# A change to a kernel

A Trainium2 kernel in raw Bass. Each change is traced through the code before it is run; then its result is given, and at the end why.

## The inputs

From the reference program:

~~~python
kernel_name = 'mk_seq_preln_d2_jaxref_r4_bf4af1'
~~~

The reference program's inputs, by name, type and shape:

~~~text
L0_attn_x: float32 [8, 512, 256]
L0_attn_W_in: float32 [256, 1024]
L0_attn_conv_k: float32 [4, 256, 512]
L0_attn_conv_b: float32 [512]
L0_attn_W_x: float32 [512, 96]
L0_attn_W_dt: float32 [64, 512]
L0_attn_b_dt: float32 [512]
L0_attn_A_log: float32 [512, 16]
L0_attn_D: float32 [512]
L0_attn_W_out: float32 [512, 256]
L0_ffn_ln1_w: float32 [256]
L0_ffn_ln1_b: float32 [256]
L0_ffn_ln2_w: float32 [256]
L0_ffn_ln2_b: float32 [256]
L0_ffn_conv_w: float32 [256, 1, 3]
L0_ffn_attn_w: float32 [256, 768]
L0_ffn_proj_w: float32 [256, 256]
L0_ffn_router_w: float32 [256, 4]
L0_ffn_expert_wv: float32 [4, 256, 2048]
L0_ffn_expert_proj: float32 [4, 1024, 256]
L1_attn_W_in: float32 [256, 1024]
L1_attn_conv_w: float32 [512, 1, 4]
L1_attn_ln_gamma: float32 [512]
L1_attn_ln_beta: float32 [512]
L1_attn_W_xproj: float32 [512, 33]
L1_attn_A_param: float32 [512, 16]
L1_attn_D: float32 [512]
L1_attn_W_out: float32 [512, 256]
L1_ffn_Wg: float32 [16, 256]
L1_ffn_bias_corr: float32 [16]
L1_ffn_W1: float32 [16, 128, 256]
L1_ffn_W2: float32 [16, 256, 128]
L1_ffn_Ws1: float32 [256, 256]
L1_ffn_Ws2: float32 [256, 256]
~~~

## The kernel

This version passes the check below. Parts that the changes do not touch are left out, as marked.

~~~python
from contextlib import ExitStack
import numpy as np
import concourse.bass as bass
from concourse import mybir
from concourse.alu_op_type import AluOpType as ALU
F32 = mybir.dt.float32
BF16 = mybir.dt.bfloat16
I32 = mybir.dt.int32
ACT = mybir.ActivationFunctionType
AX = mybir.AxisListType
NB = 8
T = 512
C = 256
LN_EXP = "natural_log_exp_and_others"
FLAT = "p a b -> p (a b)"
# ... lines 16 to 20 left out
        self.t, self.at, self.end = tensor, start, end
    def take(self, shape, dt=F32, parts=128):
        n = int(np.prod(shape))
        w = n if dt == F32 else (n + 1) // 2
        a = self.t[0:parts, self.at:self.at + w]
        self.at += w
        assert self.at <= self.end, (self.at, self.end)
        if dt != F32:
            a = a.bitcast(dt)
        if len(shape) == 2:
            a = a.rearrange("p (a b) -> p a b", b=shape[1])
        elif len(shape) == 3:
            a = a.rearrange("p (a b c) -> p a b c", b=shape[1], c=shape[2])
        return a
class Own:
    def __init__(self, sem):
        self.sem, self.n = sem, 0
    def tick(self):
        self.n += 1
        return self.sem, 1
    def now(self):
        return self.sem, self.n
class Turns:
    def __init__(self, bufs, sems, before=None):
        self.bufs, self.sems, self.n = bufs, sems, len(bufs)
        self.before = before or [0] * len(bufs)
# ... lines 47 to 54 left out
        self.sems, self.n, self.before = sems, len(sems), before
# ... lines 56 to 61 left out
class Machine:
    def __init__(self, nc, st, d, out_dram):
        self.nc, self.st, self.d, self.out = nc, st, d, out_dram
        NF = 53248 - 512
        self.Z = st.enter_context(nc.sbuf_tensor("Z", [128, NF], F32))
        PS = st.enter_context(nc.psum_tensor("PS", [128, 8, 512], F32))
        self.PS = PS
        self.banks = [PS[:, i, :] for i in range(8)]
        self.LO, self.MID, self.HI = 8960, 8960 + 8192, NF
        self.X = Arena(self.Z, 0, NF).take([32, 256])
        con = Arena(self.Z, 8192, 8192 + 768)
        self.ident = con.take([128])
        self.identb = con.take([128], BF16)
        self.maskb = con.take([128], BF16)
        self.vec = {}
        self.vv = con.take([NV])
        at = 0
        for nm, n in VECS:
            self.vec[nm] = self.vv[:, at:at + n]
            at += n
        self.eps5 = con.take([1])
        self.one = con.take([1])
        self.tri = con.take([16, 16])
        self.posy = con.take([32]).bitcast(I32)
        self.R2 = Arena(self.Z, 8960, 8960 + 8192).take([32, 256])
        self.at, self.kept = None, {0: [], 1: []}
        self.own = {n: Own(self.sem(f"own_{n}")) for n in ("dve", "act", "pool")}
        self.stage = self.sem("stage_done")
        self.con = self.sem("d_con")
        self.setup = self.sem("setup")
        self.x_first, self.x_rest = self.sem("d_x_first"), self.sem("d_x_rest")
        self.bank_free = [self.sem(f"bank_free{i}") for i in range(4)]
        self.free_n = [0] * 4
        self.d_out = self.sem("d_out")
        self.land = [self.sem(f"d_land{i}") for i in range(8)]
# ... lines 97 to 99 left out
    def sem(self, name):
        if self.at is None:
            return self.st.enter_context(self.nc.semaphore(name))
        kept = self.kept[self.at % 2]
        if self.taken == len(kept):
            kept.append(self.st.enter_context(self.nc.semaphore(name)))
        self.taken += 1
        return kept[self.taken - 1]
    def lasting(self, name):
        return self.st.enter_context(self.nc.semaphore(name))
    def begin(self, n):
        self.at, self.taken = n, 0
    def load_con(self, e):
        e.dma_start(self.ident, self.d["ident"]).then_inc(self.con, 16)
        e.dma_start(self.vv, self.d["vecs"]).then_inc(self.con, 16)
        e.dma_start(self.tri, self.d["tri"].rearrange("p (a b) -> p a b", b=16)).then_inc(self.con, 16)
    def load_x(self, e, b):
        xin = self.d["L0_attn_x"].rearrange("b (i p) c -> b p i c", p=128)
        e.dma_start(self.X[:, 4 * b:4 * b + 4, :], xin[b]).then_inc(self.x_rest if b else self.x_first, 16)
    def ring(self, bufs, uses, at=0):
        n = len(bufs)
        before = self.free_n[at:at + n]
# ... lines 122 to 125 left out
        before = self.land_n[at:at + n]
# ... lines 127 to 132 left out
    def clear(self, e, n):
        for sem in self.kept[n % 2]:
            e.sem_clear(sem)
# ... lines 136 to 138 left out
        ins = e.bn_stats(s6[:, i, :], src(i))
# ... lines 140 to 142 left out
        ins = e.bn_aggr(mv[:, i, :], s6[:, i, :])
# ... lines 144 to 152 left out
        ins = e.tensor_scalar(dst(i), src(i), mv[:, i, 0:1], r[:, i:i + 1], ALU.subtract, ALU.mult)
# ... lines 154 to 156 left out
class StageA:
    def __init__(self, m):
# ... lines 159 to 169 left out
        self.rest = ar.take([3, 512])
        self.n_tm = self.rest[:, 0:2, :].rearrange("p a (b c) -> p (a b) c", c=256)
        self.dbc = self.rest[0:96, 2, :]
# ... lines 173 to 200 left out
        self.d_B = [m.sem(f"a_d_B{i}") for i in range(2)]
        self.s = {n: m.sem("a_" + n) for n in (
# ... lines 203 to 217 left out
        if step[0] in ("conv", "step") and step[1] == 0:
# ... lines 219 to 245 left out
    START = PREP[:4] + (
# ... lines 247 to 252 left out
        (22, ("stepped", 2), ("cliph", 0), ("duh", 0), ("fill", 0, 0), ("drive", 0, 0), ("lift", 3)),
        (23, ("stepped", 3), ("softh", 1), ("cliph", 1), ("duh", 1), ("fill", 0, 1), ("drive", 0, 1)), (24, ("lifted", 1), ("lifted", 2), ("lifted", 3)))
# ... lines 255 to 261 left out
    def order(self):
        K, out = 16 * NB, [("win",), ("won",)]
        first = min(at for at, *_ in self.PREP)
        for h in range(first - 32, 2 * K + 32):
# ... lines 266 to 269 left out
            pieces = [(what, y, *rest) for y in range(NB - 1) for at, *steps in self.END if at == h - 32 * (y + 1)
                      for what, *rest in steps]
            pieces += [(what, *rest) if what in ("fill", "drive") else (what, x, *rest) for x in range(NB) for at, *steps in (self.PREP if x else self.START)
                       if at == h - 32 * (x - 1)
                       for what, *rest in steps]
# ... lines 275 to 285 left out
            if k + 2 in range(1, K):
                out.append(("fill", k + 2, f))
# ... lines 288 to 294 left out
    def walk(self, **do):
        for what, *at in self.steps:
            if what in do:
                do[what](*at)
    def sp(self, e):
# ... lines 300 to 319 left out
        def fill(k, f):
# ... lines 321 to 326 left out
        def recall(b):
# ... lines 328 to 333 left out
            e.dma_start(self.rest, self.sum(16 * b + 14)).then_inc(s["d_recall"], 16)
        self.walk(spill=spill, fill=fill, recall=recall)
    def pe(self, e):
        K = 16 * NB
        m, s, ident = self.m, self.s, self.m.ident
        e.wait_ge(m.con, 48)
# ... lines 340 to 409 left out
        def step(b, c):
            e.wait_ge(*self.over("mix", b))
            e.matmul(bank("step", b, c), self.wdt[:, c * 128:(c + 1) * 128], self.dbc[0:64, :], start=True,
                     stop=True).then_inc(s["made0"], 1)
# ... lines 414 to 431 left out
        def back(b, c):
# ... lines 433 to 436 left out
            for i in range(4):
                y = self.rest[:, i - 1, c * 128:(c + 1) * 128] if i else self.acc[b % 2][:, c * 128:(c + 1) * 128]
# ... lines 439 to 467 left out
        self.walk(win=win, tap=tap, flip=flip, lift=lift, conv=conv, mix=mix, mixc=mixc, side=side, step=step, turn=turn, back=back, proj=proj,
                  last_back=last_back, last_proj=last_proj)
    def act(self, e):
        K = 16 * NB
        m, s, own, vec = self.m, self.s, self.m.own["act"], self.m.vec
        e.wait_ge(m.con, 48)
# ... lines 474 to 492 left out
        def norm(b):
# ... lines 494 to 499 left out
            for i in range(4):
                ins = e.activation(self.n_tm[:, i, :], m.X[:, 4 * b + i, :], ACT.Identity, bias=self.nb[:, i:i + 1],
# ... lines 502 to 570 left out
        self.walk(won=won, tapped=tapped, rstd=rstd, norm=norm, flipped=flipped, lifted=lifted, conved=conved, silu=silu, siluc=siluc, mixed=mixed, softh=softh,
                  stepped=stepped, soft=soft, drive=drive, turn=turn)
    def dve(self, e):
        K = 16 * NB
        m, s, own, vec = self.m, self.s, self.m.own["dve"], self.m.vec
# ... lines 576 to 578 left out
        e.wait_ge(m.con, 48)
        e.tensor_copy(m.identb, m.ident).then_inc(m.setup, 1)
# ... lines 581 to 589 left out
        def stats(b):
# ... lines 591 to 595 left out
            dve_stats(e, own, lambda i: m.X[:, 4 * b + i, :], self.sb).then_inc(s["moments"], 1)
# ... lines 597 to 669 left out
        def back_to_x(b, j):
            o, over, before = self.bank("proj", b, j)
            e.wait_ge(*self.made("proj", b, j))
            xx = m.X[:, 4 * b + 2 * j:4 * b + 2 * j + 2, :].rearrange(FLAT)
            e.tensor_tensor(xx, xx, o, ALU.add).then_inc(*over)
# ... lines 675 to 682 left out
        def last_x(j):
            t = 4 * (NB - 1) + 2 * j
            e.wait_ge(s["lproj"], 4)
            e.tensor_tensor(m.X[:, t:t + 2, :], m.X[:, t:t + 2, :], m.PS[:, 4 + 2 * j:6 + 2 * j, 0:256], ALU.add)
        self.walk(won=won, tapped=tapped, stats=stats, minus=minus, sided=sided, clip=clip, cliph=cliph, duh=duh, recur=recur, turn=turn, gate=gate,
                  back_to_x=back_to_x, join=join, last_gate=last_gate, last_x=last_x)
    def pool(self, e):
# ... lines 690 to 695 left out
        def fill(k, f):
# ... lines 697 to 720 left out
        def odd(b):
            e.wait_ge(*self.summed(16 * b + 15))
            e.wait_ge(s["d_recall"], 16 * (b + 1))
            e.dma_start(self.rest, self.sum(16 * b + 15), accum_op=ALU.add).then_inc(s["d_rest_odd"], 16)
        self.walk(du=du, fill=fill, add=add, odd=odd)
class Route:
# ... lines 727 to 787 left out
    def act_steps(self, e):
        m, s, ring, uses, vec = self.m, self.s, self.b.ring, self.b.uses, self.m.vec
        def route(b, p):
# ... lines 791 to 804 left out
            elif p == 5:
                if b < NB - 1:
                    e.wait_ge(self.b.s["pj"], 2 * (b + 1))
# ... lines 808 to 814 left out
        s, own = self.s, self.m.own["dve"]
# ... lines 816 to 820 left out
    def dve_steps(self, e):
        m, s, own, ring, uses = self.m, self.s, self.m.own["dve"], self.b.ring, self.b.uses
        lg, gt, eq, a, ebase = self.lg, self.gt, self.eq, self.rt, self.tab[:, 67:75]
        def route(b, p):
# ... lines 825 to 836 left out
            elif p == 7:
# ... lines 838 to 849 left out
                e.tensor_reduce(o.rearrange(FLAT), gt.rearrange("p a b c -> p (a b) c"), AX.X, ALU.add).then_inc(*own.tick())
# ... lines 851 to 854 left out
            elif p == 9:
# ... lines 856 to 869 left out
                e.tensor_reduce(self.pos[:, 4 * b:4 * b + 4], a, AX.X, ALU.add).then_inc(*own.tick())
# ... lines 871 to 873 left out
    def fill(self, e, i):
# ... lines 875 to 877 left out
    def pool_steps(self, e):
        s = self.s
        def route(b, p):
            if p < 10:
                return
            if p == 10:
                e.wait_ge(s["posi"], b + 1)
                e.wait_ge(s["d_fill"], 16 * self.FILLS)
            c = 4 * b + p - 10
            e.indirect_dma_start(self.rows_n, bass.IndirectOffsetOnAxis(ap=self.posi[:, c:c + 1], axis=0),
                                 self.nt[b][p - 10], None).then_inc(s["d_rows"], 16)
        return route
class StageB:
    LAG = 3
    QUADS = 4 * NB
    PREP = (
        (-12, ("stats",)), (-11, ("rstd",)), (-10, ("norm",)), (-9, ("stats2",)), (-8, ("rstd2",)), (-6, ("norm2",)),
        (-5, ("flip",)), (-4, ("flipped",)), (-3, ("taps", 0)), (-2, ("taps", 1)), (0, ("heads", 0)),
        (1, ("turned", 0)), (2, ("swap", 0)), (3, ("swapped", 0)), (4, ("high", 0)), (5, ("rest", 0)),
        (6, ("middle", 0), ("heads", 1)), (7, ("low", 0), ("turned", 1)), (8, ("swap", 1)), (9, ("swapped", 1)),
        (10, ("high", 1)), (11, ("rest", 1)), (12, ("middle", 1), ("heads", 2)), (13, ("low", 1), ("turned", 2)),
        (14, ("swap", 2)), (15, ("swapped", 2)), (16, ("high", 2)), (17, ("rest", 2)),
        (18, ("middle", 2), ("heads", 3)), (19, ("low", 2), ("turned", 3)), (20, ("swap", 3)), (21, ("swapped", 3)),
        (22, ("high", 3)), (23, ("rest", 3)), (24, ("middle", 3)), (25, ("low", 3)), (32, ("values", 0)),
# ... lines 902 to 904 left out
    def __init__(self, m):
# ... lines 906 to 911 left out
        self.mask = ar.take([512])
# ... lines 913 to 921 left out
        self.pt = [ar.take([512]) for _ in range(8)]
        self.nm = [ar.take([4, 8]) for _ in range(2)]
        self.rest = ar.take([512])
        self.mp = [ar.take([512], BF16, parts=96) for _ in range(2)]
        self.yq = ar.take([512])
        self.rc = ar.take([4, 4])
        self.ys, self.yf = ar.take([4, 128]), ar.take([2, 512])
        self.ubank, self.tbank = m.banks[0:2], m.banks[2:4]
        self.pvb, self.end = m.banks[4], m.banks[5]
        self.route = Route(m, ar, self)
        self.scr = [m.nc.dram_tensor(f"scr{i}", [128, 3, 512], BF16, kind="Internal").ap() for i in range(6)]
        self.d_scr = [m.sem(f"b_d_scr_{w}") for w in "qk"]
        self.d_stack = [[m.sem(f"b_d_stack{w}{i}") for i in range(3)] for w in "qk"]
        self.s = {n: m.sem("b_" + n) for n in (
            "d_w", "d_sel", "ready", "moments", "rstd", "once", "hn", "prod", "hc", "hi", "sub", "mid", "p3",
            "sc", "max", "rows", "mhi", "mrest", "mmid", "mlow", "st", "exp", "pv", "yq", "yb", "ys", "yt", "yf", "pj",
            "end")}
        self.steps = self.order()
        self.uses = {}
        for step in self.steps + [("route", NB - 1, p) for p in range(Route.PIECES)]:
            if step[0] in ("heads", "swap", "values") or step[0] == "route" and step[2] in (6, 8):
                self.uses[step] = len(self.uses)
            elif step[0] == "flip" or step[0] == "route" and step[2] == 4:
# ... lines 945 to 948 left out
        for step in self.uses:
# ... lines 950 to 952 left out
        for b in range(NB - 1):
            self.route.nt[b] = [self.hp[:, i // 2, 2 + 256 * (i % 2):258 + 256 * (i % 2)] for i in range(4)]
            self.route.h2[b] = self.yf
        self.end_use = {}
        for step in self.steps:
            if step[0] in ("rows", "back", "feature", "project"):
                self.end_use[step] = len(self.end_use)
    def order(self):
        L, N = self.LAG, self.QUADS
        out = []
        for n in range(self.PREP[0][0] - 40, 10 * (N + L + 2)):
# ... lines 964 to 972 left out
            out += [("fill", i) for i in range(Route.FILLS) if n == 8 + 11 * i // 4]
            if q % 2 == 0 and 0 < q <= N:
                out.extend([("rows", q // 2 - 1)] if u == 0 else [("rowed", q // 2 - 1, u - 1)] if u < 5 else [])
            if 0 <= q - L < N:
                out.append(("weight", q - L, u))
                if u in (5, 9):
                    out.append(("pv", q - L, u // 6))
            t = q - L - 1
            if 0 <= t < N:
                if u in (1, 2, 4, 5):
                    out.append((("pv", t, 2), ("pved", t), (), ("back", t), ("backed", t))[u - 1])
# ... lines 984 to 988 left out
            for x in range(NB):
                out += [(what, x, *rest) for at, *steps in self.PREP if at == n - 40 * (x - 1) for what, *rest in steps]
# ... lines 991 to 993 left out
    def walk(self, **do):
        for what, *at in self.steps:
            if what in do:
                do[what](*at)
# ... lines 998 to 1009 left out
    def sp(self, e):
# ... lines 1011 to 1014 left out
        e.dma_start(self.mask[:, 384:512], d["mask"]).then_inc(s["d_w"], 16)
        e.dma_start(self.swap, d["swap"]).then_inc(s["d_w"], 16)
        self.route.sp(e)
        for j in range(2):
            e.dma_start(self.pt[j][0:96], d["sel"][:, 512 * j:512 * j + 512]).then_inc(s["d_sel"], 16)
        def low(b, j4):
# ... lines 1021 to 1027 left out
        def load(w):
            if w >= 2 * NB:
                return
            if w >= 3:
                e.wait_ge(s["st"], 20 * (w - 2))
# ... lines 1033 to 1039 left out
        self.walk(low=low, load=load)
    def pe(self, e):
# ... lines 1042 to 1054 left out
        def heads(b, j4):
            if b == 0 and j4 == 0:
                e.wait_ge(s["d_w"], 80)
                e.wait_ge(s["ready"], 1)
# ... lines 1059 to 1078 left out
        def most(q, u):
# ... lines 1080 to 1089 left out
            ins.then_inc(s["sc"], 1)
        def rows(g):
            r = self.end_use["rows", g]
# ... lines 1093 to 1097 left out
            ins.then_inc(s["rows"], 1)
        def weight(q, u):
            n, g = 10 * q + u, q // 2
            if u == 0 and q % 2 == 0:
                e.wait_ge(s["mlow"], g + 1)
            if n >= 2:
                e.wait_ge(s["exp"], n - 1)
            o = self.tbank[n % 2]
            for h, j, at in self.keys_of(u):
                w, h8 = 512 - 128 * j, 4 * (q % 2) + h
                e.matmul(o[:, at:at + w], stack(1, q)[:, h8, j * 128:j * 128 + 128], stack(0, q)[:, h8, j * 128:512],
                         start=True, stop=False)
                e.matmul(o[:, at:at + 128], m.maskb, m.identb, start=False, stop=False)
                ins = e.matmul(o[:, at:at + w], self.sel[:, h8, :], self.mp[g % 2][:, j * 128:512], start=False, stop=True)
            ins.then_inc(s["st"], 1)
        def pv(q, part):
            b = q // 4
            if part == 0:
                if q % 4 == 0:
                    e.wait_ge(*ring.done(self.uses["values", b, 0]))
                    e.wait_ge(*ring.done(self.uses["values", b, 1]))
                if q:
                    e.wait_ge(s["yq"], q)
            units = ((0, 1, 2, 3), (4, 5, 6, 7), (8, 9))[part]
            e.wait_ge(s["exp"], 10 * q + units[-1] + 1)
            for block in ((0,), (1, 3), (2,))[part]:
                for u in units:
                    for h, j, at in self.keys_of(u):
                        if j == block:
                            w = 512 - 128 * j
                            ins = e.matmul(self.pvb[32 * h:32 * h + 32, j * 128:512],
                                           self.vt[b % 2][:, j, 4 * (q % 4) + h, :],
                                           self.pt[(10 * q + u) % 8][:, at:at + w], start=j == 0, stop=j == 2)
            ins.then_inc(s["pv"], 1)
        def back(q):
            r = self.end_use["back", q]
            e.wait_ge(s["yq"], q + 1)
            if r:
                e.wait_ge(s["end"], r)
            for i in range(4):
                ins = e.transpose(self.end[:, i * 128:(i + 1) * 128], self.yq[:, i * 128:(i + 1) * 128], ident)
            ins.then_inc(s["yb"], 1)
        def feature(g):
            r = self.end_use["feature", g]
            e.wait_ge(s["end"], r)
            for i in range(4):
                ins = e.transpose(self.end[:, i * 128:(i + 1) * 128], self.ys[:, i, :], ident)
            ins.then_inc(s["yt"], 1)
        def project(b, j):
            r = self.end_use["project", b, j]
            e.wait_ge(s["end"], r)
            for i in (2 * j, 2 * j + 1):
                for k in range(2):
                    ins = e.matmul(self.end[:, (i % 2) * 256:(i % 2 + 1) * 256], self.yf[:, k, i * 128:(i + 1) * 128],
                                   self.wp[:, k, :], start=k == 0, stop=k == 1)
            ins.then_inc(s["pj"], 1)
        self.walk(flip=flip, heads=heads, swap=swap, values=values, most=most, rows=rows, weight=weight, pv=pv, back=back,
                  feature=feature, project=project, route=self.route.pe_steps(e))
    def act(self, e):
        m, s, ring, own, vec = self.m, self.s, self.ring, self.m.own["act"], self.m.vec
# ... lines 1158 to 1184 left out
        def valued(b, i2):
            r = self.uses["values", b, i2]
            if i2 == 0 and b >= 2:
                e.wait_ge(s["pv"], 12 * (b - 1))
# ... lines 1189 to 1191 left out
        def rowed(g, p):
            r, x = self.end_use["rows", g], self.mp[g % 2]
            if p == 0:
                e.wait_ge(s["rows"], g + 1)
                if g >= 2:
                    e.wait_ge(s["st"], 20 * (g - 1))
                e.activation(x[0:8, :], self.end[0:8, :], ACT.Copy).then_inc(s["mhi"], 1)
            elif p == 2:
                e.wait_ge(s["end"], r + 1)
                e.activation(x[32:40, :], self.rest[32:40, :], ACT.Copy).then_inc(s["mmid"], 1)
        def weight(q, u):
            n = 10 * q + u
            if n == 0:
                e.wait_ge(s["ready"], 2)
            e.wait_ge(s["st"], n + 1)
            if n >= 8:
                q0, u0 = divmod(n - 8, 10)
                e.wait_ge(s["pv"], 3 * q0 + (1 if u0 < 4 else 2 if u0 < 8 else 3))
            e.activation(self.pt[n % 8], self.tbank[n % 2], ACT.Exp).then_inc(s["exp"], 1)
        def pved(q):
            e.wait_ge(s["pv"], 3 * q + 3)
            if q:
                e.wait_ge(s["yb"], q)
            e.activation(self.yq, self.pvb, ACT.Copy).then_inc(s["yq"], 1)
        def featured(g):
            r = self.end_use["feature", g]
            e.wait_ge(s["yt"], g + 1)
            if g % 2 == 0:
                e.wait_ge(s["pj"], g)
            if g % 2 == 0 and g >= 2:
                e.wait_ge(*self.made["route", g // 2 - 1, 6])
            e.activation(self.yf[:, g % 2, :], self.end, ACT.Copy).then_inc(s["end"], 1)
        self.walk(rstd=rstd, rstd2=rstd2, flipped=flipped, high=high, middle=middle, valued=valued, rowed=rowed, weight=weight,
                  pved=pved, featured=featured, route=self.route.act_steps(e))
    def dve(self, e):
        m, s, ring, own = self.m, self.s, self.ring, self.m.own["dve"]
        def consts():
            e.wait_ge(s["d_w"], 80)
            e.memset(self.mask[:, 0:384], 0.0)
            e.tensor_copy(m.maskb, self.mask[:, 384:512]).then_inc(s["ready"], 1)
            self.route.dve(e)
            e.wait_ge(s["d_sel"], 32)
            for j in range(2):
                ins = e.tensor_copy(self.sel[:, 4 * j:4 * j + 4, :].rearrange(FLAT), self.pt[j][0:96])
            ins.then_inc(s["ready"], 1)
        def stats(b):
            dve_stats(e, own, lambda i: m.X[:, 4 * b + i, :], self.sb).then_inc(s["moments"], 1)
        def norm(b):
            e.wait_ge(s["rstd"], 2 * b + 1)
            dve_normalize(e, lambda i: m.X[:, 4 * b + i, :], lambda i: m.R2[:, 4 * b + i, :],
# ... lines 1242 to 1279 left out
        def most(q, u):
            n, g = 10 * q + u, q // 2
            e.wait_ge(s["sc"], n + 1)
            if q % 2 == 0 and u == 0 and g >= 2:
                e.wait_ge(s["rows"], g - 1)
            x, nm = self.ubank[n % 2], self.nm[g % 2]
            if n == 0:
                e.wait_ge(s["ready"], 2)
            for h, i, at in self.parts_of(u):
                w, h8 = (i + 1) * 128, 4 * (q % 2) + h
                ins = e.tensor_tensor_reduce(x[:, at:at + w], x[:, at:at + w], self.mask[:, 512 - w:512], -1.0, 3e38, ALU.add,
                                             ALU.min, nm[:, i, h8:h8 + 1])
            ins.then_inc(s["max"], 1)
        def rowed(g, p):
            x = self.mp[g % 2]
            if p == 1:
                e.wait_ge(s["mhi"], g + 1)
                if g:
                    e.wait_ge(s["mlow"], g)
                e.tensor_tensor(self.rest[32:40, :], self.end[0:8, :], x[0:8, :], ALU.subtract).then_inc(s["end"], 1)
            elif p == 3:
                e.wait_ge(s["mmid"], g + 1)
                e.tensor_tensor(x[64:72, :], self.rest[32:40, :], x[32:40, :], ALU.subtract).then_inc(s["mlow"], 1)
        def backed(q):
            e.wait_ge(s["yb"], q + 1)
# ... lines 1305 to 1307 left out
            if q % 2 == 0 and q:
                e.wait_ge(s["yt"], q // 2)
            o = self.ys[:, :, 64 * (q % 2):64 * (q % 2) + 64].rearrange("p i (h c) -> p i h c", c=16)
            e.tensor_tensor(o, x[:, :, :, 0:16], self.rc.unsqueeze(3).to_broadcast([128, 4, 4, 16]),
                            ALU.mult).then_inc(s["end"], 1)
        def projected(b, j):
            r = self.end_use["project", b, j]
            e.wait_ge(s["pj"], 2 * b + j + 1)
            rr = m.R2[:, 4 * b + 2 * j:4 * b + 2 * j + 2, :].rearrange(FLAT)
            e.tensor_tensor(rr, rr, self.end, ALU.add).then_inc(s["end"], 1)
        self.walk(consts=consts, stats=stats, norm=norm, stats2=stats2, norm2=norm2, taps=taps, turned=turned, swapped=swapped, most=most,
                  rowed=rowed, backed=backed, projected=projected, route=self.route.dve_steps(e))
    def pool(self, e):
# ... lines 1321 to 1326 left out
        def rest(b, j4):
# ... lines 1328 to 1330 left out
            e.tensor_tensor(r, r, p3[:, 0, :], ALU.subtract).then_inc(s["sub"], 1)
        def low(b, j4):
            g = 4 * b + j4
            r, p3 = self.kr[g % 2], self.parts[g % 2]
            e.wait_ge(s["mid"], g + 1)
            e.tensor_tensor(p3[:, 2, :], r, p3[:, 1, :], ALU.subtract).then_inc(s["p3"], 1)
        def fill(i):
            self.route.fill(e, i)
        self.walk(rest=rest, low=low, fill=fill, route=self.route.pool_steps(e))
class StageC:
    NE, NS = 4, 35
    def __init__(self, m, route):
        self.m, self.route = m, route
        NE, NS, posy = self.NE, self.NS, m.posy
        self.posy, self.pos, self.oh, self.run, self.tab = posy, route.pos, route.oh, route.run, route.tab
        ar = Arena(m.Z, m.MID, m.HI - 1380)
        self.wv = ar.take([NE * 4096])
# ... lines 1348 to 1363 left out
        self.s = {n: m.sem("c_" + n) for n in (
            "slot", "posy", "ht", "hs", "up", "silu", "mul", "flp", "fa", "fv", "dn", "y")}
        self.d_cv, self.d_we = m.sem("c_d_cv"), m.sem("c_d_we")
        self.d_rows = [m.sem(f"c_d_rows{i}") for i in range(3)]
        self.d_gr = m.landings(0, 4, NS)
        self.slots = [("head", 0), ("head", 1)]
        for c in range(NS + 1):
            for what, i in (("ups", c), ("rows", c + 4), ("head", c + 2), ("downs", c - 1),
# ... lines 1372 to 1374 left out
    def walk(self, **do):
        for what, at in self.slots:
            if what in do:
                do[what](at)
# ... lines 1379 to 1394 left out
    def pe(self, e):
        m, s, ident = self.m, self.s, self.m.ident
        route = self.route.pe_steps(e)
# ... lines 1398 to 1441 left out
        self.walk(head=head, ups=ups, flips=flips, downs=downs)
    def act(self, e):
        m, s = self.m, self.s
        route = self.route.act_steps(e)
# ... lines 1446 to 1466 left out
        self.walk(ups=ups, flips=flips, downs=downs)
    def dve(self, e):
        m, s, own, vec, tab = self.m, self.s, self.m.own["dve"], self.m.vec, self.tab
        t128, slots, ebase, pcol = tab[:, 0:32], tab[:, 32:67], tab[:, 67:75], tab[:, 75:76]
        route = self.route.dve_steps(e)
# ... lines 1472 to 1480 left out
        e.tensor_reduce(tb[:, 1:5], cmp_[:, :, 0:32], AX.X, ALU.add).then_inc(*own.tick())
# ... lines 1482 to 1485 left out
        for x in range(1, 4):
            ins = e.tensor_scalar(cmp_[:, x, :], slots, tb[:, x:x + 1], None, ALU.is_ge)
# ... lines 1488 to 1515 left out
        e.tensor_reduce(st0[:, 0:32], self.oh, AX.X, ALU.add).then_inc(*own.tick())
# ... lines 1517 to 1529 left out
        def ups(c):
# ... lines 1531 to 1535 left out
            if c % 4 == 3 and c // 4 < NB:
                b = c // 4
                e.tensor_tensor(m.X[:, 4 * b:4 * b + 4, :], m.X[:, 4 * b:4 * b + 4, :], m.R2[:, 4 * b:4 * b + 4, :], ALU.add)
# ... lines 1539 to 1543 left out
        self.walk(head=head, ups=ups, flips=flips)
    def pool(self, e):
        m, s = self.m, self.s
        route = self.route.pool_steps(e)
# ... lines 1548 to 1551 left out
        def rows(c):
# ... lines 1553 to 1556 left out
        for c in range(4):
            rows(c)
        self.walk(rows=rows)
class StageD:
    def __init__(self, m, c):
# ... lines 1562 to 1571 left out
        self.pj = ar.take([4, 33])
# ... lines 1573 to 1584 left out
        self.yf = [ar.take([4, 128]) for _ in range(2)]
# ... lines 1586 to 1589 left out
        for step in self.steps:
# ... lines 1591 to 1594 left out
        self.s = {n: m.sem("d_" + n) for n in (
            "d_w", "d_a", "pads", "an", "consts", "moments", "rstd", "nt", "prod", "conv", "gate", "xc",
            "xn", "bc", "raw", "dl", "sc", "zx", "grow", "floor", "wpick", "sum", "wt", "tw", "yf", "op", "acc")}
    def use(self, *step):
        return self.uses[step]
    PLAN = (
# ... lines 1601 to 1606 left out
        (("xf", 0), ("xf", 1), ("xf", 2), ("xf", 3)), (("xproj",),), (("pj",), ("soft",), ("zx",), ("clip",), ("rep",)),
        (("scalars",),))
    START = (
# ... lines 1610 to 1616 left out
        (("xf", 0), ("xf", 1), ("xf", 2), ("xf", 3), ("xproj",)), (("pj",), ("zx",), ("soft",)),
# ... lines 1618 to 1642 left out
    def walk(self, **do):
        for what, *at in self.steps:
            if what in do:
                do[what](*at)
# ... lines 1647 to 1655 left out
    def pe(self, e):
# ... lines 1657 to 1718 left out
        def turnw(w):
            e.wait_ge(s["wt"], w + 1)
            if w:
                e.wait_ge(s["yf"], w)
# ... lines 1723 to 1725 left out
        def proj(w):
            e.wait_ge(s["yf"], w + 1)
            if w:
                e.wait_ge(s["acc"], w)
            for k in range(4):
                ins = e.matmul(self.ob[:, 0:256], self.yf[w % 2][:, k, :], self.wout[:, k, :], start=k == 0, stop=k == 3)
            ins.then_inc(s["op"], 1)
        self.walk(flip=flip, lift=lift, turnx=turnx, back=back, xproj=xproj, rep=rep, sum=sums, turnw=turnw,
                  proj=proj)
    def act(self, e):
        m, s, ring, own, vec = self.m, self.s, self.ring, self.m.own["act"], self.m.vec
# ... lines 1737 to 1770 left out
        def soft(b):
# ... lines 1772 to 1775 left out
            e.activation(o, self.pj[:, :, 0], ACT.Exp).then_inc(*own.tick())
            e.wait_ge(*own.now())
            e.activation(o, o, ACT.Ln, bias=m.one).then_inc(s["raw"], 1)
        def grow(u):
            b, v = divmod(u, 16)
            i, j = divmod(v, 4)
            e.wait_ge(s["sc"], b + 1)
# ... lines 1783 to 1792 left out
        self.walk(decay=decay, rstd=rstd, flipped=flipped, lifted=lifted, silu=silu, rstd2=rstd2, xf=xf,
                  soft=soft, grow=grow, wout=wout)
    def dve(self, e):
        m, s, ring, own, vec = self.m, self.s, self.ring, self.m.own["dve"], self.m.vec
# ... lines 1797 to 1810 left out
        def stats(b):
# ... lines 1812 to 1815 left out
            dve_stats(e, own, lambda i: m.X[:, 4 * b + i, :], self.sb).then_inc(s["moments"], 1)
# ... lines 1817 to 1847 left out
        def pj(b):
# ... lines 1849 to 1853 left out
            e.tensor_copy(self.pj.rearrange(FLAT), ring.buf(u)[:, 0:132]).then_inc(*ring.over(u))
            e.wait_ge(*ring.done(u))
            e.tensor_tensor(self.src[:, :, 1:17], self.pj[:, :, 1:17], self.pj[:, :, 17:33], ALU.mult).then_inc(s["bc"], 1)
# ... lines 1857 to 1860 left out
        def scalars(b):
# ... lines 1862 to 1867 left out
            e.tensor_copy(self.dl[b % 2].rearrange(FLAT), x[:, :, 0]).then_inc(s["sc"], 1)
# ... lines 1869 to 1875 left out
        def gate(w):
# ... lines 1877 to 1881 left out
            for c in range(4):
                ins = e.scalar_tensor_tensor(self.yf[w % 2][:, c, :], self.tb[:, c * 128:(c + 1) * 128], self.dcol[:, c:c + 1],
                                             self.zx[b % 2][:, c, i * 128:(i + 1) * 128], ALU.add, ALU.mult)
            ins.then_inc(s["yf"], 1)
        def acc(w):
            e.wait_ge(s["op"], w + 1)
            e.tensor_tensor(m.X[:, w, :], m.X[:, w, :], self.ob[:, 0:256], ALU.add).then_inc(s["acc"], 1)
        self.walk(consts=consts, bound=bound, stats=stats, lifted=lifted, taps=taps, stats2=stats2, xn=xn, pj=pj, clip=clip, scalars=scalars,
                  scale=scale, gate=gate, acc=acc)
    def pool(self, e):
        m, s, ring = self.m, self.s, self.ring
        e.memset(self.xp[:, :, 0:3], 0.0).then_inc(s["pads"], 1)
        def fetch(b):
            for i in range(4 * b, 4 * b + 4):
                if i >= 4:
                    e.wait_ge(*self.d_gy.done(i - 4))
                e.indirect_dma_start(m.X[:, i, :], None, self.c.rows_y,
# ... lines 1899 to 1902 left out
        def zx(b):
            e.wait_ge(s["gate"], b + 1)
            if b >= 2:
                e.wait_ge(s["yf"], 4 * (b - 1))
# ... lines 1907 to 1920 left out
        def norm(b):
# ... lines 1922 to 1925 left out
            for i in range(4):
                ins = e.tensor_scalar(self.nt[:, i, :], m.X[:, 4 * b + i, :], mv[:, i, 0:1], r[:, i:i + 1], ALU.subtract, ALU.mult)
            ins.then_inc(s["nt"], 1)
        self.walk(fetch=fetch, zx=zx, scale=scale, norm=norm)
class StageE:
# ... lines 1931 to 1934 left out
    SEQ = (0, 1, 2, 6, 3, 4, 5, 7)
    BEGIN = (0, 2, 4, 6, 10, 16, 22, 28)
# ... lines 1937 to 1940 left out
    def __init__(self, m):
# ... lines 1942 to 1964 left out
        self.yb = [src[:, 4096 * q:4096 * (q + 1)].rearrange("p (i n) -> p i n", n=1024) for q in range(3)]
        self.nt = ar.take([4, 256])
        self.nf = [ar.take([2, 512]) for _ in range(4)]
        self.sc, self.ms, self.gm = ar.take([4, 16]), ar.take([4, 16]), ar.take([16])
# ... lines 1969 to 1997 left out
        self.s = {n: m.sem("e_" + n) for n in (
            "d_w", "ready", "moments", "rstd", "nb", "nt", "prod", "chosen", "ob", "spot", "up", "relu", "hid", "dn", "acc",
            "ends", "flat", "slot", "ht", "hs", "pu", "pr", "pm", "pd", "py", "yadd", "d_fill")}
        self.d_back = [m.sem(f"e_d_back{q}") for q in range(3)]
        self.d_spread = [m.lasting(f"e_d_spread{q}") for q in range(3)]
        self.d_y = [m.lasting(f"e_d_y{q}") for q in range(8)]
        self.d_g = [m.sem(f"e_d_g{q}") for q in range(3)]
        m.sem("e_software")
        self.d_g += [m.sem(f"e_d_g{q}") for q in range(3, self.NG)]
        self.d_e = [m.sem(f"e_d_e{g}") for g in range(4)]
        self.first, self.last = self.order()
        uses, self.uses, self.hid, self.dnx, self.read = 0, {}, {}, {}, {}
        for what, *at in self.first + self.last:
            if what in ("flip", "logits", "places"):
                for kb in range(2 if what == "flip" else 1):
                    self.uses[what, at[0], kb] = uses
                    uses += 1
# ... lines 2015 to 2040 left out
    def order(self):
        first, work = [], self.dense(6)
        start, last = self.BEGIN[self.SEQ.index(6)] + 8, self.BEGIN[-1] + 8
        for h in range(last):
# ... lines 2045 to 2050 left out
            upto = max(0, h - start) * 50 // (last - start)
# ... lines 2052 to 2055 left out
        for n, step in enumerate(self.dense(7)):
            final.append(step)
            if n % 8 == 6 and n // 8 < self.R:
                final.append(("yadd", n // 8))
        return first, final
    def walk(self, steps, do):
        for what, *at in steps:
            if what in do:
                do[what](*at)
# ... lines 2065 to 2073 left out
    def sp(self, e):
# ... lines 2075 to 2100 left out
        for q in range(self.NQ):
# ... lines 2102 to 2106 left out
                self.d_g[q % self.NG], 16)
            if q == 3:
                e.wait_ge(s["acc"], self.u1)
                e.dma_start(out[6], m.X[:, 24:28, :]).then_inc(m.d_out, 16)
        for c in range(self.NS - 8, self.NS):
            e.wait_ge(*self.scattered(c))
        for b in range(self.R):
            if b >= 3:
                e.wait_ge(s["yadd"], b - 2)
            e.dma_start(self.yb[b % 3], m.rows_z[2048 * b:2048 * (b + 1)].rearrange(
                "(i p j) c -> p i (j c)", p=128, j=4)).then_inc(self.d_back[b % 3], 16)
            if b >= 3:
                e.dma_start(out[b - 3], m.X[:, 4 * b - 12:4 * b - 8, :]).then_inc(m.d_out, 16)
        for b in range(self.R - 3, self.R):
            e.wait_ge(s["yadd"], b + 1)
            e.dma_start(out[b], m.X[:, 4 * b:4 * b + 4, :]).then_inc(m.d_out, 16)
        e.wait_ge(s["acc"], len(self.dnx))
        e.dma_start(out[7], m.X[:, 28:32, :]).then_inc(m.d_out, 16)
        e.wait_ge(m.d_out, 16 * NB)
    def loaded(self, q):
        return self.d_g[q % self.NG], 16 * (q // self.NG + 1)
    def scattered(self, c):
        return self.d_y[c % 8], 16 * (c // 8 + 1)
    def pe(self, e):
        m, s, ring, ident = self.m, self.s, self.ring, self.m.ident
        def flip(b):
            e.wait_ge(s["nt"], self.k(b) + 1)
            for kb in range(2):
                o = self.bank(e, "flip", b, kb)
                for i in range(4):
# ... lines 2137 to 2151 left out
        def places(b):
            o = self.bank(e, "places", b, 0)
            if b == 0:
                e.wait_ge(s["ready"], 1)
# ... lines 2156 to 2198 left out
        self.walk(self.first, {"flip": flip, "logits": logits, "places": places, "table": table, "hidden": hidden, "down": down})
# ... lines 2200 to 2234 left out
        self.walk(self.pairs, {"heads": heads, "ups": ups, "downs": downs})
        self.walk(self.last, {"hidden": hidden, "down": down})
    def act(self, e):
        m, s, ring, own = self.m, self.s, self.ring, self.m.own["act"]
# ... lines 2239 to 2242 left out
        def norm(b):
# ... lines 2244 to 2249 left out
            for i in range(4):
                x = m.X[:, 4 * b + i, :]
# ... lines 2252 to 2264 left out
        def sig(b):
# ... lines 2266 to 2269 left out
            e.activation(self.sc.rearrange(FLAT), ring.buf(r)[:, 0:64], ACT.Exp, scale=-1.0).then_inc(*ring.over(r))
# ... lines 2271 to 2290 left out
        self.walk(self.first, {"rstd": rstd, "norm": norm, "flipped": flipped, "sig": sig, "hidden": hidden})
        self.walk(self.pairs, {"ups": ups, "downs": downs})
        self.walk(self.last, {"hidden": hidden})
    def dve(self, e):
        m, s, ring, own = self.m, self.s, self.ring, self.m.own["dve"]
        f3 = "p a b c -> p (a b) c"
        R = self.R
        def step(ins):
            ins.then_inc(*own.tick())
            e.wait_ge(*own.now())
        def constants():
# ... lines 2302 to 2305 left out
            e.tensor_copy(self.run, self.ebase).then_inc(s["ready"], 1)
        def stats(b):
            if self.k(b):
                e.wait_ge(s["nt"], self.k(b))
            dve_stats(e, own, lambda i: m.X[:, 4 * b + i, :], self.sb).then_inc(s["moments"], 1)
# ... lines 2311 to 2316 left out
        def choose(b):
            sc, ms, gv, oh, tmp = self.sc, self.ms, self.gv, self.oh, self.tmp
            scf, gvf = sc.rearrange(FLAT), gv.rearrange(FLAT)
# ... lines 2320 to 2322 left out
            step(e.tensor_tensor(ms, sc, b3(self.bias, 1, [128, 4, 16]), ALU.add))
# ... lines 2324 to 2327 left out
            step(e.tensor_reduce(gvf, self.pair, AX.X, ALU.max))
# ... lines 2329 to 2334 left out
            step(e.tensor_reduce(self.gm, self.gt4.rearrange(f3), AX.X, ALU.add))
# ... lines 2336 to 2346 left out
            step(e.tensor_tensor(tmp4, oh4, sc.unsqueeze(2).to_broadcast([128, 4, 4, 16]), ALU.mult))
            if b < R:
                step(e.tensor_reduce(self.pick, oh.rearrange("p (i j) e -> p i e j", j=4), AX.X, ALU.add))
                e.tensor_copy(self.ohb, self.pick).then_inc(s["ob"], 1)
            step(e.tensor_reduce(self.wj.rearrange(FLAT), tmp, AX.X, ALU.add))
            step(e.tensor_reduce(self.sm, self.wj, AX.X, ALU.add))
# ... lines 2353 to 2360 left out
            e.tensor_reduce(self.cw[b - 6], tmp.rearrange("p (i j) e -> p i e j", j=4), AX.X, ALU.add).then_inc(s["chosen"], 1)
        def spots(b):
# ... lines 2363 to 2369 left out
            step(e.tensor_reduce(self.spotf, self.tmp, AX.X, ALU.add))
            e.tensor_copy(self.spot[b % 3], self.spotf).then_inc(s["spot"], 1)
        def table():
# ... lines 2373 to 2377 left out
            step(e.tensor_reduce(self.tl, self.cmp, AX.X, ALU.add))
            step(e.tensor_tensor_scan(self.pre, self.ones16, self.tl, 0.0, ALU.mult, ALU.add))
            step(e.tensor_scalar(self.c2, self.pre, self.pcol, None, ALU.is_le))
            step(e.tensor_reduce(self.es, self.c2, AX.X, ALU.add))
            step(e.tensor_tensor(self.c3, self.c2, self.tl, ALU.mult))
            step(e.tensor_reduce(self.off, self.c3, AX.X, ALU.add))
# ... lines 2384 to 2392 left out
        def down(b, x, i):
# ... lines 2394 to 2396 left out
            if x == 0:
                xx = m.X[:, 4 * b + 2 * i:4 * b + 2 * i + 2, :].rearrange(FLAT)
                e.tensor_tensor(xx, xx, o, ALU.add).then_inc(s["acc"], 1)
# ... lines 2400 to 2402 left out
            for j in range(2):
                t = 2 * i + j
                xx = m.X[:, 4 * b + t, :]
                ins = e.scalar_tensor_tensor(xx, o[:, j * 256:(j + 1) * 256], self.cw[b - 6][:, t, x - 1:x], xx, ALU.mult,
# ... lines 2407 to 2413 left out
            at = e.value_load(self.slot[0:1, q:q + 1], min_val=0, max_val=15 * 256)
            e.tensor_copy(self.wq[q % 4], self.w1f[:, bass.ds(at, 256)]).then_inc(s["hs"], 1)
        def ups(q):
            e.wait_ge(s["pr"], q + 1)
            if q >= 4:
                e.wait_ge(s["pd"], q - 3)
            e.tensor_tensor(self.hm[q % 4], self.rp[q % 4], self.ub[q % 3], ALU.mult).then_inc(s["pm"], 1)
        def yadd(b):
            e.wait_ge(self.d_back[b % 3], 16 * (b // 3 + 1))
            xx = m.X[:, 4 * b:4 * b + 4, :]
            for j in range(4):
                ins = e.tensor_tensor(xx, xx, self.yb[b % 3][:, :, 256 * j:256 * (j + 1)], ALU.add)
                if j < 3:
                    step(ins)
            ins.then_inc(s["yadd"], 1)
        self.walk(self.first, {"stats": stats, "minus": minus, "choose": choose, "spots": spots, "table": table, "down": down})
        self.walk(self.pairs, {"heads": heads, "ups": ups})
        self.walk(self.last, {"down": down, "yadd": yadd})
    def pool(self, e):
        m, s, own = self.m, self.s, self.m.own["pool"]
        e.wait_ge(s["d_w"], 112)
        def spread(b):
            if b >= 3:
# ... lines 2437 to 2445 left out
        def downs(q):
            e.wait_ge(s["py"], q + 1)
            for c in (2 * q, 2 * q + 1):
                if c >= 8:
                    e.wait_ge(*self.scattered(c - 8))
                e.indirect_dma_start(m.rows_z, bass.IndirectOffsetOnAxis(ap=self.gi[:, q % self.NG, c % 2, 257:258], axis=0),
                                     self.yo[q % 4][:, 256 * (c % 2):256 * (c % 2 + 1)], None).then_inc(self.d_y[c % 8], 16)
        self.walk(self.first, {"spread": spread})
        self.walk(self.pairs, {"downs": downs})
def program(nc, d, out_dram):
    st = ExitStack()
    with st:
        m = Machine(nc, st, d, out_dram)
        stages = []
        for n, stage in enumerate((StageA, StageB, StageC, StageD, StageE)):
            m.begin(n + 1)
            stages.append(stage(m, stages[1].route) if n == 2 else stage(m, stages[2]) if n == 3 else stage(m))
# ... lines 2463 to 2493 left out
def _shape_constants():
# ... lines 2495 to 2497 left out
    mask = np.where(p[None, :] > p[:, None], f(-1e30), f(0)).astype(f)
# ... lines 2499 to 2522 left out
    at = np.arange(96)
# ... lines 2524 to 2526 left out
    return {"tabe": tabe, "dest": dest.astype(np.int32), "pads": pads, "upper": (p[:, None] < p[None, :]).astype(f), "tab": tab, "ident": eye, "mask": mask,
# ... lines 2528 to 2534 left out
def kernel(**inputs):
# ... lines 2536 to 2547 left out
    arrays["rows"] = np.stack([x["L1_attn_ln_gamma"], x["L1_attn_ln_beta"], x["L1_attn_D"]])
# ... lines 2549 to 2565 left out
~~~

## The check

Each version is built for the chip and then run in the instruction-level simulator with its race detector on. The run must end, and the outputs must be finite and agree with the reference within bounds. A version can fail by a data race, a semaphore race, a deadlock, NaN or inf, wrong values, a read of memory that it has not written, or a refusal by the build. The simulator fills memory that was never written with NaN and refuses most reads of bytes that still belong to an earlier tile.

## Change 1, to the kernel above

~~~diff
--- before.py
+++ after.py
@@ -72,7 +72,6 @@
         con = Arena(self.Z, 8192, 8192 + 768)
         self.ident = con.take([128])
         self.identb = con.take([128], BF16)
-        self.maskb = con.take([128], BF16)
         self.vec = {}
         self.vv = con.take([NV])
         at = 0
@@ -934,7 +933,7 @@
         self.d_stack = [[m.sem(f"b_d_stack{w}{i}") for i in range(3)] for w in "qk"]
         self.s = {n: m.sem("b_" + n) for n in (
             "d_w", "d_sel", "ready", "moments", "rstd", "once", "hn", "prod", "hc", "hi", "sub", "mid", "p3",
-            "sc", "max", "rows", "mhi", "mrest", "mmid", "mlow", "st", "exp", "pv", "yq", "yb", "ys", "yt", "yf", "pj",
+            "sc", "max", "rows", "mhi", "mrest", "mmid", "mlow", "st", "exp", "cut", "pv", "yq", "yb", "ys", "yt", "yf", "pj",
             "end")}
         self.steps = self.order()
         self.uses = {}
@@ -1107,7 +1106,6 @@
                 w, h8 = 512 - 128 * j, 4 * (q % 2) + h
                 e.matmul(o[:, at:at + w], stack(1, q)[:, h8, j * 128:j * 128 + 128], stack(0, q)[:, h8, j * 128:512],
                          start=True, stop=False)
-                e.matmul(o[:, at:at + 128], m.maskb, m.identb, start=False, stop=False)
                 ins = e.matmul(o[:, at:at + w], self.sel[:, h8, :], self.mp[g % 2][:, j * 128:512], start=False, stop=True)
             ins.then_inc(s["st"], 1)
         def pv(q, part):
@@ -1119,7 +1117,7 @@
                 if q:
                     e.wait_ge(s["yq"], q)
             units = ((0, 1, 2, 3), (4, 5, 6, 7), (8, 9))[part]
-            e.wait_ge(s["exp"], 10 * q + units[-1] + 1)
+            e.wait_ge(s["cut"], 10 * q + units[-1] + 1)
             for block in ((0,), (1, 3), (2,))[part]:
                 for u in units:
                     for h, j, at in self.keys_of(u):
@@ -1227,8 +1225,7 @@
         m, s, ring, own = self.m, self.s, self.ring, self.m.own["dve"]
         def consts():
             e.wait_ge(s["d_w"], 80)
-            e.memset(self.mask[:, 0:384], 0.0)
-            e.tensor_copy(m.maskb, self.mask[:, 384:512]).then_inc(s["ready"], 1)
+            e.memset(self.mask[:, 0:384], 0.0).then_inc(s["ready"], 1)
             self.route.dve(e)
             e.wait_ge(s["d_sel"], 32)
             for j in range(2):
@@ -1336,7 +1333,18 @@
             e.tensor_tensor(p3[:, 2, :], r, p3[:, 1, :], ALU.subtract).then_inc(s["p3"], 1)
         def fill(i):
             self.route.fill(e, i)
-        self.walk(rest=rest, low=low, fill=fill, route=self.route.pool_steps(e))
+        def weight(q, u):
+            n = 10 * q + u
+            e.wait_ge(s["exp"], n + 1)
+            x = self.pt[n % 8]
+            if u < 4:
+                x = x[:, 0:128]
+                e.affine_select(x, x, [[1, 128]], ALU.is_ge, 0.0, base=0, channel_multiplier=-1).then_inc(s["cut"], 1)
+            else:
+                gap = 384 if u < 8 else 256
+                x = x.rearrange("p (a c) -> p a c", c=128)[:, 0:gap // 128 + 1:gap // 128, :]
+                e.affine_select(x, x, [[0, 2], [1, 128]], ALU.is_ge, 0.0, base=0, channel_multiplier=-1).then_inc(s["cut"], 1)
+        self.walk(rest=rest, low=low, fill=fill, weight=weight, route=self.route.pool_steps(e))
 class StageC:
     NE, NS = 4, 35
     def __init__(self, m, route):
~~~

### Trace

1. The diff, in order.
- `Machine`: `maskb` (128 bf16, 64 words) leaves the `con` arena, so `vv`, `eps5`, `one`, `tri` and `posy` move down 64 words.
- `StageB.s`: a semaphore `cut` is inserted after `exp`.
- PE `weight`: the middle matmul (`m.maskb` against `m.identb`) goes.
- PE `pv`: the wait moves from `exp` to `cut`, with the same count.
- DVE `consts`: the copy to `maskb` goes; the memset of `mask[:, 0:384]` carries `ready`.
- Pool: new `weight(q, u)`, which waits on `exp`, runs `affine_select` in place on `pt[n % 8]` and increments `cut`.

2. The arena. `con` runs from 8192 to 8960. `ident` takes 8192..8320 and `identb` 8320..8384; `vv` now starts at 8384 instead of 8448. Every view comes from `take`, so each keeps its own words and the end only moves down. Start addresses stay multiples of 4 bytes. The printed users of `maskb` were the removed matmul and the removed copy. No space question remains.

3. The semaphores. `sem` hands out `kept[at % 2]` by position, so B (n=2) shares its list with D (n=4). Inserting `cut` moves B's `pv` through `end` one place. `d_scr`, `d_stack`, `d_w` and `d_sel` and the Route's semaphores are created before it and do not move. Could a shifted position swap a DMA semaphore for an engine semaphore inside B? The names after `exp` in the list, where they are used, are all incremented by compute instructions. D's own positions do not change, and only the physical tail grows by at most one. `clear` walks the whole kept list, so `cut` is cleared too. The lines that order the clear are left out.

4. PSUM flags. For each (h, j, at), `start=True, stop=False` is followed by the `sel` matmul with `start=False, stop=True`, over the same `at:at+w`. The first sets the written-bits for the whole w, so the second adds everywhere. In a unit with two blocks the second block's start clears the bank's bits, but the first block's sum is already closed and, as the Trainium skill's PSUM page states, only the bits are cleared, not the data. The accumulation still closes.

5. Direction of the mask. The output has stack(1) (k) on partitions and stack(0) (q) on the free axis, starting at query `j*128`. The old term was the transpose of `mask`, -1e30 where key > query. The new select keeps `0 - p + i >= 0`, that is query i >= key p, and fills 0.0 elsewhere. These are the same elements, with zero after the exponential in place of exp(-1e30) = 0.

6. Which columns hold diagonal blocks? `pv` reads block 0 from units 0..3, blocks 1 and 3 from units 4..7 and block 2 from units 8, 9. The widths are 512, then 384 + 128, then 256 + 256. For u < 4 the select covers 0:128. For u in 4..7, `0:4:3` gives chunks 0 and 3, at columns 0 and 384. For u 8 and 9, `0:3:2` gives chunks 0 and 2, at columns 0 and 256. That matches j=1 at 0 and j=3 at 384, and two j=2 blocks at 0 and 256. `keys_of` is left out, so the order of j=1 before j=3 cannot be confirmed; the widths make the selected layout a consistent one.

7. Is the select legal on Pool? `pt` is fp32 in SBUF with 128 partitions; PSUM is not touched. The AP `[128, 2, 128]` steps 384 or 256 elements along the partition, inside the row of 512. The pattern `[[0, 2], [1, 128]]` has the same free shape. Input and output are the same AP, read and written element for element.

8. The chain on one `pt` slot. n=0: PE gives `st`=1, ACT writes pt[0] and gives `exp`=1, Pool waits 1, selects, and gives `cut`=1. `pv(0,0)` waits `cut` 4 and reads units 0..3. n=8: ACT has q0=0, u0=0 and waits `pv` 1, which follows `cut` >= 4, so Pool has finished pt[0]. n=12: u0=4, `pv` 2, which follows `cut` 8. n=16: u0=8, `pv` 3, which follows `cut` 10. Last: q=31, u=9, n=319, `cut` 320, awaited by `pv(31,2)`. Is there a race between the select and the next exponential? No: PE's completed `pv` stands between them each time. Only Pool increments `cut`, once per unit, and each select waits for its own `exp`.

9. Could Pool stall the others for ever? PE `weight(n)` waits for `exp` n-1, which needs Pool through ACT's own wait for `pv`. `pv(q,0)` is listed at u=5 and needs `cut` 10q+4; `pv(q,1)` at u=9 needs 10q+8; `pv(q,2)` at the next quad's u=1 needs 10q+10. All those Pool steps are earlier in the shared step list. ACT at n=10q+8 needs `pv(q,0)` from u=5; at 10q+12, `pv(q,1)` from u=9; at 10q+16, `pv(q,2)` from two positions after the quad. So every added wait points backwards in the list. Pool's `rest`, `low` and `route` now queue behind selects, but `low` waits for `mid` and `route` for `posi`, with producers that follow the same list. The lines that place `fill` and `route` show only `fill` in full; no printed wait points forward to Pool.

10. The first contents of pt. `pt[0]` and `pt[1]` carry `sel` first; the DVE copy gives `ready` 2 and ACT waits for it at n=0. Pool comes after ACT. `ready` is still incremented twice, by the memset and by the last `sel` copy. The memset's completion is now signalled itself, and the first `most` waits for 2. The reader of `mask[:, 384:512]` comes after `d_w` 80.

11. Values on the way. Future keys are no longer suppressed before `Exp`, while the row maximum in `mp` is still taken over the masked scores. An early query can meet exp(s - max) with a positive argument. fp32 overflows only past about 88; with 16-wide heads on normalized activations that is unlikely, though no printed line bounds it. Even then a select writes 0.0 rather than multiplying, so the value does not reach `pv`.

12. Weighing. Slot reuse, counts, mask sense and the step order all close. The riskiest new access is Pool's in-place write of `pt[n % 8]` between ACT and PE; it is closed by `e.wait_ge(s["exp"], n + 1)` before it and `e.wait_ge(s["cut"], 10 * q + units[-1] + 1)` after it. What is left is the hidden `keys_of` layout and a large unmasked exponential. The forecast is that the version passes.

Verdict before the run: it passes the check (chance of passing: 82 in 100).

### Result

The version produced NaN or inf.

~~~text
NonfiniteError: dt.float32@PS_set+1536:[[4096, 128], [1, 512]]_acted has 2 nonfinite elements, 0.0030517578125%
~~~

## Trying a fix

Step 11 found it: unmasked future keys reach `Exp`. `PS_set+1536` is bank 3, `tbank[1]`, read by ACT's `weight`; 2 of 128*512 values, 0.0030517578125%, came out nonfinite. Removing the `m.maskb` matmul set it off. A finite cap must precede `Exp`, with the select kept afterwards.

~~~diff
--- before.py
+++ after.py
@@ -934,5 +934,5 @@
         self.s = {n: m.sem("b_" + n) for n in (
             "d_w", "d_sel", "ready", "moments", "rstd", "once", "hn", "prod", "hc", "hi", "sub", "mid", "p3",
-            "sc", "max", "rows", "mhi", "mrest", "mmid", "mlow", "st", "exp", "cut", "pv", "yq", "yb", "ys", "yt", "yf", "pj",
+            "sc", "max", "rows", "mhi", "mrest", "mmid", "mlow", "st", "cap", "exp", "cut", "pv", "yq", "yb", "ys", "yt", "yf", "pj",
             "end")}
         self.steps = self.order()
@@ -1202,5 +1202,5 @@
             if n == 0:
                 e.wait_ge(s["ready"], 2)
-            e.wait_ge(s["st"], n + 1)
+            e.wait_ge(s["cap"], n + 1)
             if n >= 8:
                 q0, u0 = divmod(n - 8, 10)
@@ -1288,4 +1288,9 @@
                                              ALU.min, nm[:, i, h8:h8 + 1])
             ins.then_inc(s["max"], 1)
+        def weight(q, u):
+            n = 10 * q + u
+            e.wait_ge(s["st"], n + 1)
+            x = self.tbank[n % 2]
+            e.tensor_scalar(x, x, 60.0, None, ALU.min).then_inc(s["cap"], 1)
         def rowed(g, p):
             x = self.mp[g % 2]
@@ -1314,5 +1319,5 @@
             e.tensor_tensor(rr, rr, self.end, ALU.add).then_inc(s["end"], 1)
         self.walk(consts=consts, stats=stats, norm=norm, stats2=stats2, norm2=norm2, taps=taps, turned=turned, swapped=swapped, most=most,
-                  rowed=rowed, backed=backed, projected=projected, route=self.route.dve_steps(e))
+                  rowed=rowed, weight=weight, backed=backed, projected=projected, route=self.route.dve_steps(e))
     def pool(self, e):
         s = self.s
~~~

The cap bounds every exponent at 60, so `Exp` stays finite; allowed keys lie near or below zero and are unchanged, and Pool still zeroes future ones. The chain `st`, `cap`, `exp`, `cut` counts one per unit, and bank reuse still waits for `exp`. The risks are one more semaphore, a left-out wait that makes the new DVE step circular, and the hidden `keys_of` order. They look small. Chance of passing: 85 in 100.

The patched version passed the check.

The pass confirms that bounding the scores before `Exp` removes the nonfinite values, with the select kept; it was not run on a chip. It cures the fault that the check reports, an inf out of `Exp`; the elements that the select zeroes were replaced before `pv` without the cap too. "A finite cap must precede `Exp`" is too strong: the removed `m.maskb` matmul also kept `Exp` finite. The patch gives up the direct handoff from PE to ACT, puts a DVE pass in each unit, and caps columns without a diagonal block too.

## Why change 1 failed

The rule is the check's own: NaN or inf out of `Exp` fails it, even where a later instruction overwrites the value. Before the change, the -1e30 term hid from `Exp` the same keys that `most` hides from the row maximum. DVE `most` still adds `self.mask` before it reduces, so the subtracted maximum bounds visible keys only.

For a chip, the select's 0.0 fill should replace those elements before `pv`; no chip result was shown (not run).

The trace in hindsight. Step 11 went wrong in its weighing. It found the right mechanism, then called overflow past 88 "unlikely" because heads are 16 wide and activations normalized, and itself noted that no printed line bounds it. It also reasoned that "a select writes 0.0 rather than multiplying, so the value does not reach `pv`". That concerns the output, while the check also fails inf out of `Exp` on the way.

Step 5 holds for the final values: a zero written after the exponential stands in for exp(-1e30). It does not settle the intermediate ones, which differ. Step 12 repeated the concern and still ranked the `pt` handoff as the riskiest access.

With no bound on future scores, finiteness was unproved from the code alone. That scores really go past the limit came only from the run. The ordering counts of steps 8 and 9 recount correctly, and the patched version keeps the select's handoff as it was.

To carry over. When a causal mask moves from before the exponential to after it, while the subtracted maximum still covers only visible keys, check that every masked score minus that maximum stays, or is capped, below the fp32 exp limit, because this check also fails an inf out of `Exp` that is later overwritten.
